# Graph layer with attention over sorted edges, gated experts and message passing

A Trainium2 kernel in raw Bass, and a series of changes to it. Each change is traced through the code, then its result is given.

The kernel runs one graph layer as a series of functions, each with a block in which every engine it uses has its own program and semaphores carry all order between engines. `first_pass` streams products through the tensor engine while the vector engine sorts edge keys; gpsimd then walks the sorted keys in chunks of `CH` = 128 columns, gathers each chunk, copies it to `rows_dram` and scatters segment ends into `end_id`. `attend` reads those rows in halves of 64 columns with two buffers each for keys, indices, gathered rows and sums, gathers table rows through gpsimd, runs scans on the vector engine and stores running sums to `sums_dram` through the sync engine. `second_pass` brings adjacency chunks into `NBUF` = 5 slots of `adj`, where the scalar and vector engines turn them into weights in place before the tensor engine multiplies them. The long loops are `Fori` loops, some with run-time trip counts, so the waits in them are written as multiples of the trip index.

## The inputs

The reference program's inputs, by name, type and shape:

~~~text
x: float32 [10000, 128]
adj: float32 [10000, 10000]
L0_gnn_item_feat: float32 [10000, 128]
L0_gnn_W_item: float32 [128, 128]
L0_gnn_b_item: float32 [128]
L0_gnn_W_user: float32 [128, 128]
L0_gnn_b_user: float32 [128]
L0_ffn_W_gat: float32 [128, 16]
L0_ffn_att_src: float32 [4, 4]
L0_ffn_att_dst: float32 [4, 4]
L0_ffn_b_gat: float32 [16]
L0_ffn_ln_gamma: float32 [16]
L0_ffn_ln_beta: float32 [16]
L0_ffn_W1: float32 [4, 128, 256]
L0_ffn_b1: float32 [4, 256]
L0_ffn_W2: float32 [4, 256, 128]
L0_ffn_b2: float32 [4, 128]
L0_ffn_edge_index: int32 [2, 524288]
L1_gnn_W: float32 [128, 128]
L1_gnn_B: float32 [128]
L1_ffn_gamma: float32 [128]
L1_ffn_beta: float32 [128]
L1_ffn_Wr: float32 [128, 8]
L1_ffn_br: float32 [8]
L1_ffn_W1: float32 [8, 128, 256]
L1_ffn_b1: float32 [8, 256]
L1_ffn_W2: float32 [8, 256, 128]
L1_ffn_b2: float32 [8, 128]
~~~

## The kernel

This version passes the check below. Parts that the changes do not touch are left out, as marked.

~~~python
import concourse.bass as bass
from concourse import mybir
from contextlib import ExitStack
F32 = mybir.dt.float32
I32 = mybir.dt.int32
ALU = mybir.AluOpType
ACT = mybir.ActivationFunctionType
AX = mybir.AxisListType
P = 128
N = 10000
D = 128
EPS = 1e-5
UB = 500
NUB = N // UB
NT = -(-N // P)
NPAD = NT * P
CT = 8
NCH = -(-NT // CT)
NBUF = 5
E = 524288
ROW = E // P
LOGP, LOGR = 7, 12
DST_SHIFT = 14
FIELD = (1 << DST_SHIFT) - 1
KEY_BASE = 0x30000000
CH = 128
HF = CH // 2
CHMAX = (E + N) // (P * CH) + 1
RMAX = CHMAX * CH
BIG = 1 << 20
NEG = -1e30
H0, C0 = 4, 4
HC = C0 + 1
NF = H0 * HC
TABW = NF + 2 * H0
STW = NF + H0
HID = 256
BLANK = RMAX * STW // 48
def keep(shared, sem):
    shared["used_sems"].append(sem)
    return sem
def pool_sem(nc, shared, name):
    return shared["stack"].enter_context(nc.semaphore(name))
def clear_semaphores(nc, shared):
    with nc.Block() as block:
        @block.gpsimd
        def _(pool):
            for sem in shared["used_sems"]:
                pool.sem_clear(sem)
    shared["used_sems"] = []
def hold(eng, sem, value, passed):
    eng.wait_ge(sem, value)
    eng.sem_inc(passed, 1)
# ... lines 54 to 65 left out
def prepare(nc, shared, x_t, item_t, edges, w_item_t, b_item, y0_dram):
    with ExitStack() as ctx:
        sb = lambda name, shape, dt=F32: ctx.enter_context(nc.sbuf_tensor(name, shape, dt))
        pb = lambda name, shape: ctx.enter_context(nc.psum_tensor(name, shape, F32))
        sem = lambda name: keep(shared, ctx.enter_context(nc.semaphore(name)))
# ... lines 71 to 102 left out
        counted, total_ready = sem("p_counted"), sem("p_total_ready")
        held = sem("p_held")
        zeroed, ids_stored = sem("p_zeroed"), sem("p_ids_stored")
        block = ctx.enter_context(nc.Block())
# ... lines 107 to 181 left out
        def _(act):
            with act.Fori(0, NUB) as b:
                hold(act, centred, b + 1, held)
                nc.scalar.activation(sq[:, bass.ds(b * UB, UB)], xc[:, bass.ds(b * UB, UB)], ACT.Square).then_inc(squared, 1)
            with act.Fori(0, NUB // 2) as i:
                nc.scalar.preload_act_table_set("natural_log_exp_and_others")
                for u in range(2):
                    hold(act, var_ready, 2 * i + u + 1, held)
                    nc.scalar.activation(sq[:, bass.ds((2 * i + u) * UB, UB)], var_ps[u][:, 0:UB], ACT.Ln,
                                         bias=s["eps"][:, 0:1]).then_inc(var_free, 1)
                    hold(act, var_free, 2 * i + u + 3, held)
                    nc.scalar.activation(sq[:, bass.ds((2 * i + u) * UB, UB)], sq[:, bass.ds((2 * i + u) * UB, UB)],
                                         ACT.Exp, scale=-0.5).then_inc(rstd_ready, 1)
# ... lines 195 to 241 left out
def first_pass(nc, shared, adj_t, w_user_t, b_user, y0_dram, r_dram, keys_dram, rows_dram, sums_dram):
    with ExitStack() as ctx:
        sb = lambda name, shape, dt=F32: ctx.enter_context(nc.sbuf_tensor(name, shape, dt))
        pb = lambda name, shape: ctx.enter_context(nc.psum_tensor(name, shape, F32))
        sem = lambda name: keep(shared, ctx.enter_context(nc.semaphore(name)))
# ... lines 247 to 251 left out
        b_u = sb("f_b_user", [P, 1])
        cur = sb("f_cur", [P, CH], I32)
        nxt = sb("f_nxt", [P, CH], I32)
        dst = sb("f_dst", [P, CH + 1], I32)
        same = sb("f_same", [P, CH], I32)
        target = sb("f_target", [P, CH], I32)
        place = sb("f_place", [P, CH], I32)
        row_cur = sb("f_row_cur", [P, 1], I32)
        row_nxt = sb("f_row_nxt", [P, 1], I32)
# ... lines 261 to 267 left out
        acc_free, acc_ready = sem("f_acc_free"), sem("f_acc_ready")
        r_stored = sem("f_r_stored")
        blank_made, blanks_stored = sem("f_blank_made"), pool_sem(nc, s, "f_blanks_stored")
        sorted_step = sem("f_sorted_step")
        unflipped = sem("f_unflipped")
        turned, turn_free = sem("f_turned"), sem("f_turn_free")
        place_made = sem("f_place_made")
        keys_stored = pool_sem(nc, s, "f_keys_stored")
        row_ready = sem("f_row_ready")
        chunk_in = pool_sem(nc, s, "f_chunk_in")
        ends_ready = sem("f_ends_ready")
        index_step = sem("f_index_step")
        rows_stored = pool_sem(nc, s, "f_rows_stored")
        ends_stored = pool_sem(nc, s, "f_ends_stored")
        held = sem("f_held")
        block = ctx.enter_context(nc.Block())
        K = [s["keys"][:, n, :].bitcast(F32) for n in range(4)]
        KI = [s["keys"][:, n, :] for n in range(4)]
# ... lines 286 to 366 left out
            pe.wait_ge(sorted_step, done_cols[20])
            turn(K[0], 128)
            turn(K[3], 136)
            with pe.Fori(14, NUB) as ub:
                products(ub, 0, NCH)
        @block.scalar
        def _(act):
            act.dma_start(w_user[:], w_user_t).then_inc(small_in, 16)
            act.dma_start(b_u[:], b_user).then_inc(small_in, 16)
            act.dma_start(y[:], y0_dram[:, 0:UB]).then_inc(y_in, 16)
            act.wait_ge(small_in, 32)
            def finish(ub, more):
                act.wait_ge(acc_ready, ub + 1)
                act.wait_ge(r_stored, 16 * ub)
                if more:
                    act.dma_start(y[:], y0_dram[:, bass.ds((ub + 1) * UB, UB)]).then_inc(y_in, 16)
                nc.scalar.activation(r[:], acc[:, 0:UB], ACT.Relu, bias=b_u[:, 0:1]).then_inc(acc_free, 1)
                act.wait_ge(acc_free, ub + 2)
                act.dma_start(r_dram[:, bass.ds(ub * UB, UB)], r[:]).then_inc(r_stored, 16)
            def unturn(dst, group, sign=None):
                for q in range(8):
                    act.wait_ge(turned, group + (q + 1))
                    if sign is None:
                        nc.scalar.copy(dst[:, q * 512:(q + 1) * 512], tp[q % 4][:]).then_inc(turn_free, 1)
                    else:
# ... lines 392 to 398 left out
                unturn(K[2], 16 * (k - 13) + 8, s["sign"][:, k - 12:k - 11] if k < 19 else None)
                finish(k - 8, True)
            unturn(K[0], 112)
            unturn(K[3], 120)
            with act.Fori(12, 14) as ub:
                finish(ub, True)
            unturn(K[1], 128)
            unturn(K[2], 136)
            with act.Fori(14, NUB - 1) as ub:
                finish(ub, True)
            finish(NUB - 1, False)
            act.wait_ge(r_stored, 16 * NUB)
        @block.vector
        def _(dve):
            steps = [0]
            def exchange(pairs):
                for lo_in, hi_in, lo_out, hi_out, up in pairs:
                    nc.vector.tensor_tensor(lo_out, lo_in, hi_in, ALU.min if up else ALU.max)
                    ins = nc.vector.tensor_tensor(hi_out, lo_in, hi_in, ALU.max if up else ALU.min)
                steps[0] += 1
                ins.then_inc(sorted_step, 1)
                dve.wait_ge(sorted_step, steps[0])
            def stage(bufs_in, bufs_out, b, k):
# ... lines 422 to 466 left out
            nc.vector.tensor_copy(row_cur[:], s["row_first"][:])
            nc.vector.tensor_scalar(row_nxt[:], s["row_first"][:], 1, None, ALU.add).then_inc(row_ready, 1)
            dve.wait_ge(place_made, 1)
            with dve.Fori(0, count) as i:
                dve.wait_ge(chunk_in, 32 * i + 32)
                nc.vector.tensor_scalar(row_cur[:], row_cur[:], 1, None, ALU.add)
                nc.vector.tensor_scalar(row_nxt[:], row_nxt[:], 1, None, ALU.add)
                nc.vector.tensor_scalar(dst[:, 0:CH], cur[:], DST_SHIFT, FIELD, ALU.logical_shift_right, ALU.bitwise_and)
                nc.vector.tensor_scalar(dst[:, CH:CH + 1], nxt[:, 0:1], DST_SHIFT, FIELD, ALU.logical_shift_right,
                                        ALU.bitwise_and).then_inc(index_step, 1)
                dve.wait_ge(index_step, 3 * i + 1)
                nc.vector.tensor_tensor(same[:], dst[:, 0:CH], dst[:, 1:CH + 1], ALU.is_equal).then_inc(index_step, 1)
                dve.wait_ge(index_step, 3 * i + 2)
                dve.wait_ge(ends_stored, i * (16 * CH))
                nc.vector.scalar_tensor_tensor(out=target[:], in0=same[:], scalar=float(BIG), in1=dst[:, 0:CH],
                                               op0=ALU.mult, op1=ALU.add)
                nc.vector.tensor_scalar(place[:], place[:], CH, None, ALU.add).then_inc(index_step, 1)
                dve.wait_ge(index_step, 3 * i + 3)
                dve.sem_inc(ends_ready, 1)
        @block.gpsimd
        def _(pool):
            nc.gpsimd.iota(place[:], [[1, CH]], base=-CH, channel_multiplier=RMAX).then_inc(place_made, 1)
            nc.gpsimd.memset(blank[:], 0.0).then_inc(blank_made, 1)
            pool.wait_ge(blank_made, 1)
            sums_flat = sums_dram.rearrange("(p c) f -> p (c f)", p=P)
            with pool.Fori(0, RMAX * STW // BLANK) as i:
                pool.dma_start(sums_flat[:, bass.ds(i * BLANK, BLANK)], blank[:]).then_inc(blanks_stored, 16)
            pool.wait_ge(blanks_stored, RMAX * STW // BLANK * 16)
            pool.wait_ge(sorted_step, done_rows[20])
            for half, n in ((0, 0), (1, 3)):
                pool.dma_start(keys_dram[half * E:(half + 1) * E].rearrange("(p j) -> p j", p=P), KI[n]).then_inc(keys_stored, 16)
            pool.wait_ge(keys_stored, 32)
            count = pool.value_load(s["chunks"][0:1, 0:1], min_val=1, max_val=CHMAX)
            by_chunk = keys_dram.rearrange("(n j) -> n j", j=CH)
            with pool.Fori(0, count) as i:
                hold(pool, index_step, 3 * i, held)
                pool.wait_ge(row_ready, 1)
                pool.indirect_dma_start(cur[:], None, by_chunk, bass.IndirectOffsetOnAxis(ap=row_cur[:, 0:1], axis=0)).then_inc(chunk_in, 16)
                pool.indirect_dma_start(nxt[:], None, by_chunk, bass.IndirectOffsetOnAxis(ap=row_nxt[:, 0:1], axis=0)).then_inc(chunk_in, 16)
                pool.wait_ge(chunk_in, 32 * i + 32)
                pool.dma_start(rows_dram[:, bass.ds(i * CH, CH)], cur[:]).then_inc(rows_stored, 16)
                hold(pool, ends_ready, i + 1, held)
                for j in range(CH):
                    pool.indirect_dma_start(s["end_id"], bass.IndirectOffsetOnAxis(ap=target[:, j:j + 1], axis=0),
                                            place[:, j:j + 1], None, bounds_check=N - 1, oob_is_err=False).then_inc(ends_stored, 16)
                hold(pool, rows_stored, 16 * i + 16, held)
            pool.dma_start(rows_dram[:, bass.ds(count * CH, CH)], cur[:]).then_inc(rows_stored, 16)
            hold(pool, rows_stored, 16 * count + 16, held)
            hold(pool, ends_stored, count * (16 * CH), held)
def layernorm(nc, shared, name, add=None, gamma=None, beta=None):
    with ExitStack() as ctx:
        sb = lambda what, shape, dt=F32: ctx.enter_context(nc.sbuf_tensor(f"{name}_{what}", shape, dt))
        pb = lambda what, shape: ctx.enter_context(nc.psum_tensor(f"{name}_{what}", shape, F32))
        sem = lambda what: keep(shared, ctx.enter_context(nc.semaphore(f"{name}_{what}")))
# ... lines 521 to 525 left out
        var_ps = [pb(f"var{u}", [P, 512]) for u in range(2)]
        held, add_in, gain_in, added = sem("held"), sem("add_in"), sem("gain_in"), sem("added")
        centred, squared, scaled, normed = sem("centred"), sem("squared"), sem("scaled"), sem("normed")
        mean_free, mean_ready, var_free, var_ready = sem("mean_free"), sem("mean_ready"), sem("var_free"), sem("var_ready")
# ... lines 530 to 533 left out
        def _(sp):
            if add is not None:
                sp.dma_start(x[:], s["x_in"]).then_inc(add_in, 16)
                sp.dma_start(y[:, 0:N], add).then_inc(add_in, 16)
                sp.wait_ge(add_in, 32)
            if gamma is not None:
                sp.dma_start(gain[:, 0:1], gamma).then_inc(gain_in, 16)
                sp.dma_start(gain[:, 1:2], beta).then_inc(gain_in, 16)
                sp.wait_ge(gain_in, 32)
# ... lines 543 to 560 left out
        def _(act):
            with act.Fori(0, NUB) as b:
                hold(act, centred, b + 1, held)
                nc.scalar.activation(at(sq, b), at(y, b), ACT.Square).then_inc(squared, 1)
            with act.Fori(0, NUB // 2) as i:
                nc.scalar.preload_act_table_set("natural_log_exp_and_others")
                for u in range(2):
                    b = 2 * i + u
                    hold(act, var_ready, b + 1, held)
                    nc.scalar.activation(at(sq, b), var_ps[u][:, 0:UB], ACT.Ln, bias=s["eps"][:, 0:1]).then_inc(var_free, 1)
                    hold(act, var_free, b + 3, held)
                    nc.scalar.activation(at(sq, b), at(sq, b), ACT.Exp, scale=-0.5).then_inc(rstd_ready, 1)
        @block.vector
# ... lines 574 to 599 left out
def node_table(nc, shared, w_gat, att_src, att_dst):
    with ExitStack() as ctx:
        sb = lambda name, shape, dt=F32: ctx.enter_context(nc.sbuf_tensor(name, shape, dt))
        pb = lambda name, shape: ctx.enter_context(nc.psum_tensor(name, shape, F32))
        sem = lambda name: keep(shared, ctx.enter_context(nc.semaphore(name)))
# ... lines 605 to 614 left out
        def _(sp):
            sp.dma_start(w[:], w_gat).then_inc(small_in, 16)
            for n, v in enumerate((att_src, att_dst)):
                sp.dma_start(att[:, n, :], v.to_broadcast([P, H0 * C0])).then_inc(small_in, 16)
            sp.wait_ge(table_ready, 1)
            sp.dma_start(s["table"].rearrange("(p t) f -> p (t f)", p=P), table[:].rearrange("p t f -> p (t f)")).then_inc(table_stored, 16)
            sp.wait_ge(table_stored, 16)
        @block.gpsimd
        def _(pool):
            for k in range(H0):
                ins = nc.gpsimd.memset(table[:, :, k * HC + C0:k * HC + HC], 1.0)
            ins.then_inc(padded, 1)
        @block.tensor
        def _(pe):
            pe.wait_ge(small_in, 48)
            by_tile = s["y"][:].rearrange("p (n t) -> p t n", t=NT)
            for t in range(NT):
                at = t % 32 * 16
                ins = nc.tensor.matmul(h_ps[:, t // 32, at:at + 16], by_tile[:, t, :], w[:], start=True, stop=True)
            ins.then_inc(h_ready, 1)
# ... lines 635 to 653 left out
                    ins = nc.vector.tensor_tensor(
                        prod[:, :, k * C0:(k + 1) * C0], heads[:, :, k, :],
                        att[:, n:n + 1, k * C0:(k + 1) * C0].to_broadcast([P, NT, C0]), ALU.mult)
                step(ins)
                step(nc.vector.tensor_reduce(table[:, :, NF + n * H0:NF + n * H0 + H0],
                                             prod[:].rearrange("p t (k c) -> p t k c", c=C0), AX.X, ALU.add))
            dve.sem_inc(table_ready, 1)
def attend(nc, shared, rows_dram, sums_dram):
    with ExitStack() as ctx:
        sb = lambda name, shape, dt=F32: ctx.enter_context(nc.sbuf_tensor(name, shape, dt))
        pb = lambda name, shape: ctx.enter_context(nc.psum_tensor(name, shape, F32))
        sem = lambda name: keep(shared, ctx.enter_context(nc.semaphore(name)))
        s = shared
        keys = [sb(f"a_keys{u}", [P, HF], I32) for u in range(2)]
        field = sb("a_field", [P, HF], I32)
        dst = sb("a_dst", [P, HF], I32)
        is_loop = sb("a_is_loop", [P, HF], I32)
        index = [sb(f"a_index{u}", [P, HF], I32) for u in range(2)]
        first = [sb(f"a_first{u}", [P, HF]) for u in range(2)]
        rest_ = [sb(f"a_rest{u}", [P, HF]) for u in range(2)]
        wall = [sb(f"a_wall{u}", [P, HF]) for u in range(2)]
        got = [sb(f"a_got{u}", [P, HF, TABW]) for u in range(2)]
        start = sb("a_start", [P, H0, HF])
# ... lines 677 to 695 left out
        place_f = sb("a_place_f", [P, 1])
        target_f = sb("a_target_f", [P, 1])
        place = sb("a_place", [P, 1], I32)
        target = sb("a_target", [P, 1], I32)
        ended = sb("a_ended", [P, STW])
        mix = sb("a_mix", [P, 6, NF])
        tr_ps = pb("a_tr", [P, 4, P])
        back_ps = pb("a_back", [P, 4, P])
        held = sem("a_held")
        keys_in = [sem(f"a_keys_in{u}") for u in range(2)]
        keys_used = sem("a_keys_used")
        row_in, row_ready, row_got_in, row_set = sem("a_row_in"), sem("a_row_ready"), pool_sem(nc, s, "a_row_got_in"), sem("a_row_set")
        index_ready, got_in, got_used = sem("a_index_ready"), [pool_sem(nc, s, f"a_got_in{u}") for u in range(2)], sem("a_got_used")
        prep_step, main_step = sem("a_prep_step"), sem("a_main_step")
        gaps_ready, weights_ready = sem("a_gaps_ready"), sem("a_weights_ready")
        sums_ready, sums_stored = sem("a_sums_ready"), [sem(f"a_sums_stored{u}") for u in range(2)]
        end_step, tails_ready, turned = sem("a_end_step"), sem("a_tails_ready"), sem("a_turned")
        gap_ready, gap_exp, carry_ready, carry_turned = sem("a_gap_ready"), sem("a_gap_exp"), sem("a_carry_ready"), sem("a_carry_turned")
        place_in, ended_in, mix_ready, mix_exp = pool_sem(nc, s, "a_place_in"), pool_sem(nc, s, "a_ended_in"), sem("a_mix_ready"), sem("a_mix_exp")
        last_in = sem("a_last_in")
        fixed, fixed_stored, edges_done = sem("a_fixed"), pool_sem(nc, s, "a_fixed_stored"), sem("a_edges_done")
        block = ctx.enter_context(nc.Block())
        sums_flat = sums_dram.rearrange("(p c) f -> p (c f)", p=P)
        @block.sync
        def _(sp):
            count = sp.value_load(s["chunks"][0:1, 0:1], min_val=1, max_val=CHMAX)
            sp.dma_start(row_key[:], rows_dram[:, 0:1], allow_slow_non_contiguous=True).then_inc(row_in, 16)
            for u in range(2):
                sp.dma_start(keys[u][:], rows_dram[:, u * HF:(u + 1) * HF]).then_inc(keys_in[u], 16)
            with sp.Fori(0, count) as i:
                for u in range(2):
                    sp.wait_ge(keys_used, 2 * i + u + 1)
                    sp.dma_start(keys[u][:], rows_dram[:, bass.ds((i + 1) * CH + u * HF, HF)]).then_inc(keys_in[u], 16)
                    sp.wait_ge(sums_ready, 2 * i + u + 1)
                    sp.dma_start(sums_flat[:, bass.ds((i * CH + u * HF) * STW, HF * STW)],
                                 sums[u][:].rearrange("p c f -> p (c f)")).then_inc(sums_stored[u], 16)
            sp.dma_start(last_key[:], rows_dram[:, bass.ds(count * CH - 1, 1)], allow_slow_non_contiguous=True).then_inc(last_in, 16)
            for u in range(2):
                hold(sp, sums_stored[u], 16 * count, held)
                hold(sp, keys_in[u], 16 * count + 16, held)
            sp.sem_inc(edges_done, 1)
        @block.gpsimd
        def _(pool):
            count = pool.value_load(s["chunks"][0:1, 0:1], min_val=1, max_val=CHMAX)
            pool.wait_ge(row_ready, 1)
            pool.indirect_dma_start(row_got[:], None, s["table"], bass.IndirectOffsetOnAxis(ap=row_index[:, 0:1], axis=0)).then_inc(row_got_in, 16)
            pool.sem_inc(got_used, 2)
            with pool.Fori(0, count) as i:
                for u in range(2):
                    hold(pool, index_ready, 2 * i + u + 1, held)
                    hold(pool, got_used, 2 * i + u + 1, held)
                    for j in range(HF):
                        pool.indirect_dma_start(got[u][:, j, :], None, s["table"],
                                                bass.IndirectOffsetOnAxis(ap=index[u][:, j:j + 1], axis=0)).then_inc(got_in[u], 16)
            pool.wait_ge(edges_done, 1)
            pool.indirect_dma_start(place[:], None, s["end_id"], bass.IndirectOffsetOnAxis(ap=row_index[:, 0:1], axis=0)).then_inc(place_in, 16)
            pool.wait_ge(place_in, 16)
            pool.indirect_dma_start(ended[:], None, sums_dram, bass.IndirectOffsetOnAxis(ap=place[:, 0:1], axis=0)).then_inc(ended_in, 16)
            pool.wait_ge(fixed, 1)
            pool.indirect_dma_start(sums_dram, bass.IndirectOffsetOnAxis(ap=target[:, 0:1], axis=0), ended[:], None,
                                    bounds_check=P * RMAX - 1, oob_is_err=False).then_inc(fixed_stored, 16)
            pool.wait_ge(fixed_stored, 16)
        @block.scalar
        def _(act):
            count = act.value_load(s["chunks"][0:1, 0:1], min_val=1, max_val=CHMAX)
            with act.Fori(0, count) as i:
                for u in range(2):
                    act.wait_ge(gaps_ready, 2 * i + u + 1)
                    nc.scalar.activation(weight[:], weight[:], ACT.Exp).then_inc(weights_ready, 1)
            act.wait_ge(gap_ready, 1)
            nc.scalar.activation(join[:, 5:7, :], join[:, 5:7, :], ACT.Exp).then_inc(gap_exp, 1)
            act.wait_ge(mix_ready, 1)
            nc.scalar.activation(mix[:, 1:3, :], mix[:, 1:3, :], ACT.Exp).then_inc(mix_exp, 1)
        @block.vector
        def _(dve):
            count = dve.value_load(s["chunks"][0:1, 0:1], min_val=1, max_val=CHMAX)
            steps = [0]
            def step(ins, sem):
                steps[0] += 1
                ins.then_inc(sem, 1)
                dve.wait_ge(sem, steps[0])
            dve.wait_ge(row_in, 16)
            step(nc.vector.tensor_scalar(row_dst[:], row_key[:], DST_SHIFT, FIELD, ALU.logical_shift_right, ALU.bitwise_and), row_set)
            step(nc.vector.tensor_scalar(row_index[:], row_dst[:], N - 1, None, ALU.min), row_set)
            dve.sem_inc(row_ready, 1)
            nc.vector.memset(top[1][:, :, HF:HF + 1], NEG)
            step(nc.vector.memset(sums[1][:, HF - 1, :], 0.0), row_set)
            dve.wait_ge(row_got_in, 16)
            step(nc.vector.tensor_copy(a_dst[1][:, :, HF - 1], row_got[:, NF + H0:TABW]), row_set)
            PREP, MAIN = 4, 9
            def prep(u, n):
# ... lines 787 to 798 left out
                done(nc.vector.scalar_tensor_tensor(out=dst[:], in0=dst[:], scalar=1, in1=is_loop[:], op0=ALU.add, op1=ALU.mult), 3)
                dve.sem_inc(held, 1)
                done(nc.vector.tensor_tensor(dst[:], dst[:], field[:], ALU.add), 4)
                nc.vector.tensor_scalar(index[u][:], dst[:], N - 1, None, ALU.min).then_inc(index_ready, 1)
                dve.wait_ge(index_ready, n + 1)
                dve.sem_inc(keys_used, 1)
            def halves(u, i):
# ... lines 806 to 809 left out
                def done(ins, k):
                    ins.then_inc(main_step, 1)
                    dve.wait_ge(main_step, at + k)
                dve.wait_ge(got_in[u], i * (16 * HF) + 16 * HF)
                nc.vector.tensor_copy(t[:, :, 0:1], top[before][:, :, HF:HF + 1])
                done(nc.vector.tensor_tensor(start[:], g[:, :, NF + H0:TABW].rearrange("p j k -> p k j"), each(first[u]), ALU.mult), 1)
# ... lines 816 to 824 left out
                nc.vector.tensor_tensor(weight[:, 1], score[:], t[:, :, 1:HF + 1], ALU.subtract)
                done(nc.vector.tensor_tensor(weight[:, 0], t[:, :, 0:HF], t[:, :, 1:HF + 1], ALU.subtract), 6)
                done(nc.vector.tensor_tensor(weight[:, 0], weight[:, 0], each(wall[u]), ALU.add), 7)
                dve.sem_inc(gaps_ready, 1)
                dve.wait_ge(weights_ready, n + 1)
                for k in range(H0):
                    ins = nc.vector.tensor_tensor(value[:, k * HC:(k + 1) * HC, :],
                                                  g[:, :, k * HC:(k + 1) * HC].rearrange("p j c -> p c j"),
                                                  weight[:, 1, k:k + 1, :].to_broadcast([P, HC, HF]), ALU.mult)
                done(ins, 8)
                dve.sem_inc(got_used, 1)
                dve.wait_ge(sums_stored[u], 16 * i)
                for f in range(NF):
                    nc.vector.tensor_tensor_scan(sums[u][:, :, f], weight[:, 0, f // HC, :], value[:, f, :],
                                                 sums[before][:, HF - 1, f:f + 1], ALU.mult, ALU.add)
                done(nc.vector.tensor_copy(sums[u][:, :, NF:STW], t[:, :, 1:HF + 1].rearrange("p k j -> p j k")), 9)
                dve.sem_inc(sums_ready, 1)
            prep(0, 0)
            with dve.Fori(0, count) as i:
                prep(1, 2 * i + 1)
                halves(0, i)
                prep(0, 2 * i + 2)
                halves(1, i)
# ... lines 848 to 865 left out
            S, M, T, F = (rows[:, n, :] for n in range(4))
            CONT, WHOLE, THROUGH, WALL, ON, RATIO, SHARE, PART = (join[:, n, :] for n in range(8))
# ... lines 868 to 886 left out
            step(nc.vector.tensor_copy(carry[:], back_ps[:, 0:3, 0:NF]))
            dve.wait_ge(place_in, 16)
            dve.wait_ge(ended_in, 16)
            for k in range(H0):
                nc.vector.tensor_scalar(mix[:, 0, k * HC:(k + 1) * HC], s["ones"][:, 0:HC], ended[:, NF + k:NF + k + 1], None, ALU.mult)
# ... lines 892 to 896 left out
            step(nc.vector.tensor_tensor(mix[:, 2, :], carry[:, 0, :], mix[:, 3, :], ALU.subtract))
            dve.sem_inc(mix_ready, 1)
            dve.wait_ge(mix_exp, 1)
            nc.vector.tensor_tensor(mix[:, 4, :], ended[:, 0:NF], mix[:, 1, :], ALU.mult)
            step(nc.vector.tensor_tensor(mix[:, 5, :], carry[:, 1, :], mix[:, 2, :], ALU.mult))
            nc.vector.tensor_tensor(ended[:, 0:NF], mix[:, 4, :], mix[:, 5, :], ALU.add)
            step(nc.vector.tensor_copy(ended[:, NF:STW], mix[:, 3, :].rearrange("p (k c) -> p k c", c=HC)[:, :, 0]))
            dve.sem_inc(fixed, 1)
        @block.tensor
        def _(pe):
            pe.wait_ge(tails_ready, 1)
            for n in range(4):
                ins = nc.tensor.transpose(tr_ps[0:NF, n, :], tail[:, n, :], s["ident"][:])
            ins.then_inc(turned, 1)
            pe.wait_ge(carry_ready, 1)
            for n, v in enumerate((run_top[:, 0:P], run_sum[:, 0:P], join[:, 2, :])):
                ins = nc.tensor.transpose(back_ps[:, n, 0:NF], v, s["ident"][0:NF, 0:NF])
            ins.then_inc(carry_turned, 1)
# ... lines 915 to 952 left out
def graph_gates(nc, shared, sums_dram, b_gat, ln_gamma, ln_beta):
    with ExitStack() as ctx:
        sb = lambda name, shape, dt=F32: ctx.enter_context(nc.sbuf_tensor(name, shape, dt))
        pb = lambda name, shape: ctx.enter_context(nc.psum_tensor(name, shape, F32))
        sem = lambda name: keep(shared, ctx.enter_context(nc.semaphore(name)))
        s = shared
        Q = H0 * C0
# ... lines 960 to 971 left out
        gate_ps = [pb(f"g_ps{u}", [P, 512]) for u in range(2)]
        ends_in, got_in, rows_in = sem("g_ends_in"), pool_sem(nc, s, "g_got_in"), sem("g_rows_in")
        step_done, var_ready, rooted = sem("g_step"), sem("g_var_ready"), sem("g_rooted")
        raised, exp_done, gates_ready = sem("g_raised"), sem("g_exp_done"), sem("g_gates_ready")
# ... lines 976 to 978 left out
        def _(sp):
            sp.dma_start(ends[:], s["end_id"].rearrange("(p t) o -> p (t o)", p=P)).then_inc(ends_in, 16)
            for n, v in enumerate((b_gat, ln_gamma, ln_beta)):
                sp.dma_start(rows[:, n, :], v.to_broadcast([P, Q])).then_inc(rows_in, 16)
        @block.gpsimd
        def _(pool):
            pool.wait_ge(ends_in, 16)
            for t in range(NT):
                pool.indirect_dma_start(got[:, t, :], None, sums_dram,
                                        bass.IndirectOffsetOnAxis(ap=ends[:, t:t + 1], axis=0)).then_inc(got_in, 16)
        @block.vector
        def _(dve):
# ... lines 991 to 996 left out
            per_node = lambda v: v[:].rearrange("p (t o) -> p t o", o=1).to_broadcast([P, NT, Q])
            dve.wait_ge(got_in, 16 * NT)
            dve.wait_ge(rows_in, 48)
            heads = got[:, :, 0:NF].rearrange("p t (k c) -> p t k c", c=HC)
# ... lines 1001 to 1027 left out
        def _(act):
            act.wait_ge(var_ready, 1)
            nc.scalar.activation(var[:], var[:], ACT.Sqrt).then_inc(rooted, 1)
            act.wait_ge(raised, 1)
            nc.scalar.activation(gate[:], gate[:], ACT.Exp).then_inc(exp_done, 1)
            turn_gates_act(nc, act, s, C0, gate_ps, bank_free, bank_ready)
        @block.tensor
        def _(pe):
            turn_gates_pe(nc, pe, s, gate, C0, gate_ps, gates_ready, bank_free, bank_ready)
def routed_gates(nc, shared, w_r, b_r):
    with ExitStack() as ctx:
        sb = lambda name, shape, dt=F32: ctx.enter_context(nc.sbuf_tensor(name, shape, dt))
        pb = lambda name, shape: ctx.enter_context(nc.psum_tensor(name, shape, F32))
        sem = lambda name: keep(shared, ctx.enter_context(nc.semaphore(name)))
        s = shared
        E_ = 8
# ... lines 1044 to 1058 left out
        def _(sp):
            sp.dma_start(w[:], w_r).then_inc(w_in, 16)
            sp.dma_start(bias[:], b_r.to_broadcast([P, E_])).then_inc(w_in, 16)
        @block.tensor
        def _(pe):
            pe.wait_ge(w_in, 32)
            by_tile = s["y"][:].rearrange("p (n t) -> p t n", t=NT)
            for t in range(NT):
                ins = nc.tensor.matmul(score_ps[:, t // 64, t % 64 * E_:t % 64 * E_ + E_], by_tile[:, t, :], w[:],
                                       start=True, stop=True)
            ins.then_inc(score_ready, 1)
            turn_gates_pe(nc, pe, s, gate, E_, gate_ps, gates_ready, bank_free, bank_ready)
        @block.scalar
        def _(act):
            act.wait_ge(raised, 1)
            nc.scalar.activation(gate[:], gate[:], ACT.Exp).then_inc(exp_done, 1)
            turn_gates_act(nc, act, s, E_, gate_ps, bank_free, bank_ready)
# ... lines 1076 to 1095 left out
def experts(nc, shared, name, E_, w1_d, b1_d, w2_d, b2_d, out):
    with ExitStack() as ctx:
        sb = lambda what, shape, dt=F32: ctx.enter_context(nc.sbuf_tensor(f"{name}_{what}", shape, dt))
        pb = lambda what, shape: ctx.enter_context(nc.psum_tensor(f"{name}_{what}", shape, F32))
        sem = lambda what: keep(shared, ctx.enter_context(nc.semaphore(f"{name}_{what}")))
# ... lines 1101 to 1109 left out
        acc = [pb(f"acc{u}", [P, 512]) for u in range(2)]
        held = sem("held")
        w_in = sem("w_in")
        up_ready, up_free, gate_free = sem("up_ready"), sem("up_free"), sem("gate_free")
# ... lines 1114 to 1118 left out
        def _(sp):
            sp.dma_start(w1[:].rearrange("p e h -> p (e h)"), w1_d).then_inc(w_in, 16)
            sp.dma_start(b1[:].rearrange("p e h -> p (e h)"), b1_d).then_inc(w_in, 16)
            sp.dma_start(w2[:].rearrange("p e h d -> p (e h d)"), w2_d).then_inc(w_in, 16)
            sp.dma_start(b2[:], b2_d).then_inc(w_in, 16)
            if out is not None:
                with sp.Fori(0, NUB) as b:
                    sp.wait_ge(acc_free, b + 3)
                    sp.dma_start(out[:, bass.ds(b * UB, UB)], at(x, b)).then_inc(stored, 16)
                sp.wait_ge(stored, 16 * NUB)
# ... lines 1129 to 1158 left out
        def _(act):
            act.wait_ge(w_in, 64)
            act.sem_inc(hid_free, 2)
            with act.Fori(0, NUB) as b:
                for e in range(E_):
                    n = b * E_ + e
                    act.wait_ge(up_ready, n + 1)
                    act.wait_ge(hid_free, n + 1)
                    for h in range(2):
                        ins = nc.scalar.activation(hid[e % 2][:, h, :], up_ps[e % 2][:, h, 0:UB], ACT.Gelu, bias=b1[:, e, h:h + 1])
                    ins.then_inc(hid_ready, 1)
                    act.wait_ge(hid_ready, n + 1)
                    act.sem_inc(up_free, 1)
        @block.vector
        def _(dve):
            with dve.Fori(0, NUB // 2) as i:
                for u in range(2):
                    b = 2 * i + u
                    for e in range(E_):
                        n = b * E_ + e
                        dve.wait_ge(hid_ready, n + 1)
                        for h in range(2):
                            ins = nc.vector.tensor_tensor(hid[e % 2][:, h, :], hid[e % 2][:, h, :], gate_ps[e % 2][:, 0:UB], ALU.mult)
                        ins.then_inc(hid_scaled, 1)
                        dve.wait_ge(hid_scaled, n + 1)
                        dve.sem_inc(gate_free, 1)
                    dve.wait_ge(acc_ready, b + 1)
                    nc.vector.tensor_tensor(at(x, b), at(x, b), acc[u][:, 0:UB], ALU.add).then_inc(acc_free, 1)
def second_pass(nc, shared, adj_t, w_msg, b_msg):
    with ExitStack() as ctx:
        sb = lambda name, shape, dt=F32: ctx.enter_context(nc.sbuf_tensor(name, shape, dt))
        pb = lambda name, shape: ctx.enter_context(nc.psum_tensor(name, shape, F32))
        sem = lambda name: keep(shared, ctx.enter_context(nc.semaphore(name)))
# ... lines 1192 to 1203 left out
        adj_used, acc_free, acc_ready = sem("m_adj_used"), sem("m_acc_free"), sem("m_acc_ready")
        logged, inverted, squared, raised, weighted = (sem("m_logged"), sem("m_inverted"), sem("m_squared"),
                                                       sem("m_raised"), sem("m_weighted"))
        block = ctx.enter_context(nc.Block())
# ... lines 1208 to 1226 left out
        def _(pe):
            pe.wait_ge(w_in, 32)
            pe.sem_inc(msg_free, 2)
            pe.sem_inc(acc_free, 1)
            for t in range(NT):
                g, q = divmod(t, 4)
                if q == 0:
                    pe.wait_ge(msg_free, g + 1)
                nc.tensor.matmul(msg_ps[g % 2][:, q * D:(q + 1) * D], y[:, t * P:(t + 1) * P], w[:], start=True, stop=False)
                ins = nc.tensor.matmul(msg_ps[g % 2][:, q * D:(q + 1) * D], s["ones"][0:1, :], b_row[:], start=False, stop=True)
                if q == 3 or t == NT - 1:
                    ins.then_inc(msg_ready, 1)
            pe.wait_ge(msg_free, -(-NT // 4) + 2)
            with pe.Fori(0, NUB) as ub:
                pe.wait_ge(acc_free, ub + 1)
                for c in range(NCH):
                    pe.wait_ge(weighted, NCH * ub + (c + 1))
                    for k in range(min(CT, NT - c * CT)):
                        ins = nc.tensor.matmul(acc[:, 0:UB], msg[:, c * CT + k, :], adj[:, c % NBUF, k * UB:(k + 1) * UB],
                                               start=(c == 0 and k == 0), stop=(c * CT + k == NT - 1))
                    ins.then_inc(adj_used, 1)
                pe.wait_ge(adj_used, NCH * ub + NCH)
                pe.sem_inc(acc_ready, 1)
        @block.scalar
        def _(act):
            for g in range(-(-NT // 4)):
                n = min(4, NT - 4 * g)
                act.wait_ge(msg_ready, g + 1)
                nc.scalar.copy(msg[:, 4 * g:4 * g + n, :].rearrange("p t d -> p (t d)"), msg_ps[g % 2][:, 0:n * D]).then_inc(msg_free, 1)
            act.wait_ge(msg_free, -(-NT // 4) + 2)
            def invert(ub, c, at_least):
                n, v = width(c), inv[c % 2]
                act.wait_ge(adj_in[c % NBUF], 32 * ub + 16 * (c // NBUF + 1))
                if at_least is not None:
                    act.wait_ge(weighted, at_least)
                nc.scalar.activation(v[:, 0:n], adj[:, c % NBUF, 0:n], ACT.Ln, bias=s["tiny"][:, 0:1]).then_inc(logged, 1)
                act.wait_ge(logged, NCH * ub + (c + 1))
                nc.scalar.activation(v[:, 0:n], v[:, 0:n], ACT.Exp, scale=-1.0).then_inc(inverted, 1)
            def raise_(ub, c):
                n, v = width(c), inv[c % 2]
                act.wait_ge(squared, NCH * ub + (c + 1))
                nc.scalar.activation(v[:, 0:n], v[:, 0:n], ACT.Exp, bias=s["minus2"][:, 0:1], scale=-2.0).then_inc(raised, 1)
            nc.scalar.preload_act_table_set("natural_log_exp_and_others")
            invert(0, 0, None)
            with act.Fori(0, NUB - 1) as ub:
                nc.scalar.preload_act_table_set("natural_log_exp_and_others")
# ... lines 1273 to 1284 left out
        def _(dve):
            def square(ub, c):
                n, v = width(c), inv[c % 2]
                dve.wait_ge(inverted, NCH * ub + (c + 1))
                nc.vector.scalar_tensor_tensor(out=v[:, 0:n], in0=v[:, 0:n], scalar=-2.0, in1=v[:, 0:n],
                                               op0=ALU.add, op1=ALU.mult).then_inc(squared, 1)
            def weigh(ub, c):
                n, v = width(c), inv[c % 2]
                dve.wait_ge(raised, NCH * ub + (c + 1))
                r = adj[:, c % NBUF, 0:n]
                nc.vector.scalar_tensor_tensor(out=r, in0=r, scalar=1.0, in1=v[:, 0:n], op0=ALU.is_lt, op1=ALU.mult).then_inc(weighted, 1)
            def gather(ub):
                dve.wait_ge(acc_ready, ub + 1)
                nc.vector.tensor_tensor(x[:, bass.ds(ub * UB, UB)], x[:, bass.ds(ub * UB, UB)], acc[:, 0:UB], ALU.add).then_inc(acc_free, 1)
            square(0, 0)
            with dve.Fori(0, NUB - 1) as ub:
                for c in range(NCH):
                    if c < NCH - 1:
                        square(ub, c + 1)
                    else:
                        square(ub + 1, 0)
                    weigh(ub, c)
                gather(ub)
            ub = NUB - 1
            for c in range(NCH):
                if c < NCH - 1:
# ... lines 1311 to 1313 left out
def layer_kernel(nc, a, out, stop=99):
    with ExitStack() as ctx:
        dram = lambda name, shape, dt=F32: nc.dram_tensor(name, shape, dt).ap()
        y0_dram = dram("d_y0", [P, N])
        r_dram = dram("d_r", [P, N])
        keys_dram = dram("d_keys", [2 * E], I32)
        rows_dram = dram("d_rows", [P, RMAX + CH], I32)
        sums_dram = dram("d_sums", [P * RMAX, STW])
        sb = lambda name, shape, dt=F32: ctx.enter_context(nc.sbuf_tensor(name, shape, dt))
# ... lines 1323 to 1330 left out
        with ExitStack() as early:
            shared["keys"] = early.enter_context(nc.sbuf_tensor("keys", [P, 4, ROW], I32))
            shared["h"] = early.enter_context(nc.sbuf_tensor("h_items", [P, NT, D], F32))
# ... lines 1334 to 1348 left out
        with ExitStack() as late:
            shared["gates"] = late.enter_context(nc.sbuf_tensor("gates0", [8, NPAD], F32))
# ... lines 1351 to 1357 left out
        with ExitStack() as late:
            shared["gates"] = late.enter_context(nc.sbuf_tensor("gates1", [8, NPAD], F32))
# ... lines 1360 to 1389 left out
def kernel(**inputs):
# ... lines 1391 to 1395 left out
    aps = {k: nc.dram_tensor(k, v.shape, mybir.dt.from_np(v.dtype), kind="ExternalInput").ap() for k, v in arrays.items()}
    out = nc.dram_tensor("out_t", (D, N), F32, kind="ExternalOutput").ap()
# ... lines 1398 to 1401 left out
~~~

## The check

Each version is built for the chip and then run in the instruction-level simulator with its race detector on. The run must end, and the outputs must be finite and agree with the reference within bounds. A version can fail by a data race (a PSUM bank conflict among them), a semaphore race, a deadlock, NaN or inf, wrong values, a read of memory that it has not written, or a refusal by the build. The simulator fills memory that was never written with NaN and refuses most reads of bytes that still belong to an earlier tile.

## Change 1, to the kernel above

This one passes the check and is taken as given; a later change starts from it.

~~~diff
--- before.py
+++ after.py
@@ -375,9 +375,10 @@
             act.dma_start(b_u[:], b_user).then_inc(small_in, 16)
             act.dma_start(y[:], y0_dram[:, 0:UB]).then_inc(y_in, 16)
             act.wait_ge(small_in, 32)
+            act.sem_inc(r_stored, 16)
             def finish(ub, more):
                 act.wait_ge(acc_ready, ub + 1)
-                act.wait_ge(r_stored, 16 * ub)
+                act.wait_ge(r_stored, 16 * ub + 16)
                 if more:
                     act.dma_start(y[:], y0_dram[:, bass.ds((ub + 1) * UB, UB)]).then_inc(y_in, 16)
                 nc.scalar.activation(r[:], acc[:, 0:UB], ACT.Relu, bias=b_u[:, 0:1]).then_inc(acc_free, 1)
@@ -407,7 +408,7 @@
             with act.Fori(14, NUB - 1) as ub:
                 finish(ub, True)
             finish(NUB - 1, False)
-            act.wait_ge(r_stored, 16 * NUB)
+            act.wait_ge(r_stored, 16 * NUB + 16)
         @block.vector
         def _(dve):
             steps = [0]
@@ -477,12 +478,13 @@
                 dve.wait_ge(index_step, 3 * i + 1)
                 nc.vector.tensor_tensor(same[:], dst[:, 0:CH], dst[:, 1:CH + 1], ALU.is_equal).then_inc(index_step, 1)
                 dve.wait_ge(index_step, 3 * i + 2)
-                dve.wait_ge(ends_stored, i * (16 * CH))
                 nc.vector.scalar_tensor_tensor(out=target[:], in0=same[:], scalar=float(BIG), in1=dst[:, 0:CH],
                                                op0=ALU.mult, op1=ALU.add)
                 nc.vector.tensor_scalar(place[:], place[:], CH, None, ALU.add).then_inc(index_step, 1)
                 dve.wait_ge(index_step, 3 * i + 3)
                 dve.sem_inc(ends_ready, 1)
+                dve.wait_ge(ends_stored, i * (16 * CH) + 16 * CH)
+                dve.sem_inc(row_ready, 1)
         @block.gpsimd
         def _(pool):
             nc.gpsimd.iota(place[:], [[1, CH]], base=-CH, channel_multiplier=RMAX).then_inc(place_made, 1)
@@ -499,8 +501,7 @@
             count = pool.value_load(s["chunks"][0:1, 0:1], min_val=1, max_val=CHMAX)
             by_chunk = keys_dram.rearrange("(n j) -> n j", j=CH)
             with pool.Fori(0, count) as i:
-                hold(pool, index_step, 3 * i, held)
-                pool.wait_ge(row_ready, 1)
+                hold(pool, row_ready, i + 1, held)
                 pool.indirect_dma_start(cur[:], None, by_chunk, bass.IndirectOffsetOnAxis(ap=row_cur[:, 0:1], axis=0)).then_inc(chunk_in, 16)
                 pool.indirect_dma_start(nxt[:], None, by_chunk, bass.IndirectOffsetOnAxis(ap=row_nxt[:, 0:1], axis=0)).then_inc(chunk_in, 16)
                 pool.wait_ge(chunk_in, 32 * i + 32)
@@ -722,6 +723,7 @@
             sp.dma_start(row_key[:], rows_dram[:, 0:1], allow_slow_non_contiguous=True).then_inc(row_in, 16)
             for u in range(2):
                 sp.dma_start(keys[u][:], rows_dram[:, u * HF:(u + 1) * HF]).then_inc(keys_in[u], 16)
+                sp.sem_inc(sums_stored[u], 16)
             with sp.Fori(0, count) as i:
                 for u in range(2):
                     sp.wait_ge(keys_used, 2 * i + u + 1)
@@ -833,7 +835,7 @@
                                                   weight[:, 1, k:k + 1, :].to_broadcast([P, HC, HF]), ALU.mult)
                 done(ins, 8)
                 dve.sem_inc(got_used, 1)
-                dve.wait_ge(sums_stored[u], 16 * i)
+                dve.wait_ge(sums_stored[u], 16 * i + 16)
                 for f in range(NF):
                     nc.vector.tensor_tensor_scan(sums[u][:, :, f], weight[:, 0, f // HC, :], value[:, f, :],
                                                  sums[before][:, HF - 1, f:f + 1], ALU.mult, ALU.add)
@@ -1240,7 +1242,7 @@
             with pe.Fori(0, NUB) as ub:
                 pe.wait_ge(acc_free, ub + 1)
                 for c in range(NCH):
-                    pe.wait_ge(weighted, NCH * ub + (c + 1))
+                    pe.wait_ge(weighted, NCH * ub + (c + 2))
                     for k in range(min(CT, NT - c * CT)):
                         ins = nc.tensor.matmul(acc[:, 0:UB], msg[:, c * CT + k, :], adj[:, c % NBUF, k * UB:(k + 1) * UB],
                                                start=(c == 0 and k == 0), stop=(c * CT + k == NT - 1))
@@ -1258,7 +1260,7 @@
                 n, v = width(c), inv[c % 2]
                 act.wait_ge(adj_in[c % NBUF], 32 * ub + 16 * (c // NBUF + 1))
                 if at_least is not None:
-                    act.wait_ge(weighted, at_least)
+                    act.wait_ge(weighted, at_least + 1)
                 nc.scalar.activation(v[:, 0:n], adj[:, c % NBUF, 0:n], ACT.Ln, bias=s["tiny"][:, 0:1]).then_inc(logged, 1)
                 act.wait_ge(logged, NCH * ub + (c + 1))
                 nc.scalar.activation(v[:, 0:n], v[:, 0:n], ACT.Exp, scale=-1.0).then_inc(inverted, 1)
@@ -1296,6 +1298,7 @@
             def gather(ub):
                 dve.wait_ge(acc_ready, ub + 1)
                 nc.vector.tensor_tensor(x[:, bass.ds(ub * UB, UB)], x[:, bass.ds(ub * UB, UB)], acc[:, 0:UB], ALU.add).then_inc(acc_free, 1)
+            dve.sem_inc(weighted, 1)
             square(0, 0)
             with dve.Fori(0, NUB - 1) as ub:
                 for c in range(NCH):
~~~

## Change 2, on top of change 1

~~~diff
--- before.py
+++ after.py
@@ -733,7 +733,7 @@
                                  sums[u][:].rearrange("p c f -> p (c f)")).then_inc(sums_stored[u], 16)
             sp.dma_start(last_key[:], rows_dram[:, bass.ds(count * CH - 1, 1)], allow_slow_non_contiguous=True).then_inc(last_in, 16)
             for u in range(2):
-                hold(sp, sums_stored[u], 16 * count, held)
+                hold(sp, sums_stored[u], 16 * count + 16, held)
                 hold(sp, keys_in[u], 16 * count + 16, held)
             sp.sem_inc(edges_done, 1)
         @block.gpsimd
~~~

The change raises by 16 the count of `sums_stored[u]` for which the sync engine holds before it increments `edges_done`. Two things are to be checked: whether that count is reached only once the last store of `sums[u]` into `sums_dram` has landed, and whether the early `sem_inc` on `sums_stored[u]` agrees with the vector engine's wait for `16 * i + 16`.

`sp.sem_inc(sums_stored[u], 16)` runs once for each `u` ahead of the loop, and the `Fori` then issues `count` stores of `sums[u]`, each adding 16. The semaphore ends at 16 * count + 16, and the new hold asks for exactly that total. The Trainium skill, on DMA, says that a completion increment is made of single steps from engines that finish independently, and that only the full count means the data landed. At the total no step is missing, so the last store is in `sums_dram`. All `count` stores are issued before the hold, so it can be met, and `sp.sem_inc(edges_done, 1)` follows it.

When `halves(u, i)` reaches `dve.wait_ge(sums_stored[u], 16 * i + 16)`, trips 0 to i - 1 account for i stores of `sums[u]`. The store of trip i stands behind `sp.wait_ge(sums_ready, 2 * i + u + 1)`, which is met only after these scans. The largest possible value is 16 + 16 * i, the one awaited, so every earlier store has landed. On trip 0 the early increment alone supplies the 16.

Verdict: it passes the check.

Result: the version passed the check.

## Change 3, to the kernel above

~~~diff
--- before.py
+++ after.py
@@ -477,7 +477,6 @@
                 dve.wait_ge(index_step, 3 * i + 1)
                 nc.vector.tensor_tensor(same[:], dst[:, 0:CH], dst[:, 1:CH + 1], ALU.is_equal).then_inc(index_step, 1)
                 dve.wait_ge(index_step, 3 * i + 2)
-                dve.wait_ge(ends_stored, i * (16 * CH))
                 nc.vector.scalar_tensor_tensor(out=target[:], in0=same[:], scalar=float(BIG), in1=dst[:, 0:CH],
                                                op0=ALU.mult, op1=ALU.add)
                 nc.vector.tensor_scalar(place[:], place[:], CH, None, ALU.add).then_inc(index_step, 1)
~~~

The change removes the vector engine's wait on `ends_stored` ahead of the writes to `target` and `place` in `first_pass`. Two things are to be checked: whether all of the previous chunk's indirect DMAs have finished with `target` when `scalar_tensor_tensor` rewrites it, and whether they have finished reading `place` when `tensor_scalar` adds `CH` to it.

In trip i - 1 gpsimd issues `CH` = 128 scatters with offsets from `target[:, j:j + 1]`; it issues trip i's gathers into `cur` and `nxt` after them. The Trainium skill, on DMA, says that gpsimd DMAs have one queue with descriptors made by Q7 cores, that all 16 engines post each completion, and that a later descriptor's completion proves earlier ones on that engine's queue have finished reading. The vector engine opens trip i with `dve.wait_ge(chunk_in, 32 * i + 32)`. Two gathers a trip add 16 each, so this is the full count through trip i. The earlier scatters were generated before those gathers, so their offsets in `target` have been read when `scalar_tensor_tensor` runs.

`place[:, j:j + 1]` is the scatters' source. Finished reading is all that adding `CH` to it requires, and the same wait on `chunk_in` proves it on all 16 engines. Writes to `end_id` touch neither buffer, and `hold(pool, ends_stored, count * (16 * CH), held)` collects them at the end. Trip 0 has no previous chunk.

Verdict: it passes the check.

Result: the version passed the check.

## Change 4, to the kernel above

~~~diff
--- before.py
+++ after.py
@@ -483,6 +483,8 @@
                 nc.vector.tensor_scalar(place[:], place[:], CH, None, ALU.add).then_inc(index_step, 1)
                 dve.wait_ge(index_step, 3 * i + 3)
                 dve.sem_inc(ends_ready, 1)
+                dve.wait_ge(ends_stored, i * (16 * CH) + 16 * CH)
+                dve.sem_inc(row_ready, 1)
         @block.gpsimd
         def _(pool):
             nc.gpsimd.iota(place[:], [[1, CH]], base=-CH, channel_multiplier=RMAX).then_inc(place_made, 1)
~~~

The change makes the vector engine end each chunk in `first_pass` by waiting for that chunk's `ends_stored` count and then incrementing `row_ready`. Two things are to be checked: whether the gpsimd engine can issue all `CH` indirect DMAs of the chunk while the vector engine waits, and whether further increments of `row_ready` leave the gpsimd wait for 1 and the order set by `index_step` sound.

`dve.sem_inc(ends_ready, 1)` stands just before the new wait, so `hold(pool, ends_ready, i + 1, held)` can be met while the vector engine is stopped. The loop over `j` behind it issues 128 scatters with no wait between them, and each adds 16 to `ends_stored`: 2048 a chunk. The new wait asks for (i + 1) * 2048, exactly what trips 0 to i supply, and the scatters of trip i + 1 need a further `ends_ready`. Gpsimd needs nothing more from the vector engine before its 128 issues are done, so the wait ends.

`row_ready` reaches 1 with the first `tensor_scalar` on `row_nxt` and only rises after that, so `pool.wait_ge(row_ready, 1)` stays met. The new lines leave `index_step` at three increments a trip. At 3 * i the additions to `row_cur` and `row_nxt` of the previous trip are done, because they precede that trip's three increments on a queue the Trainium skill, on PSUM, calls strict FIFO. The next additions stand behind `dve.wait_ge(chunk_in, 32 * i + 32)`, after the gathers that use those rows have landed.

Verdict: it passes the check.

Result: the version passed the check.

## Change 5, on top of change 2

~~~diff
--- before.py
+++ after.py
@@ -1242,7 +1242,7 @@
             with pe.Fori(0, NUB) as ub:
                 pe.wait_ge(acc_free, ub + 1)
                 for c in range(NCH):
-                    pe.wait_ge(weighted, NCH * ub + (c + 2))
+                    pe.wait_ge(weighted, NCH * ub + (c + 1))
                     for k in range(min(CT, NT - c * CT)):
                         ins = nc.tensor.matmul(acc[:, 0:UB], msg[:, c * CT + k, :], adj[:, c % NBUF, k * UB:(k + 1) * UB],
                                                start=(c == 0 and k == 0), stop=(c * CT + k == NT - 1))
~~~

The change lowers by one the count of `weighted` for which the tensor engine waits before each group of matmuls in `second_pass`, leaving the early `sem_inc` in place. Two things are to be checked: whether `weigh` has finished with `adj[:, c % NBUF]` when the matmuls of group `c` read it, and whether `adj_used` rises only once that slot is free to be refilled.

`dve.sem_inc(weighted, 1)` stands before `square(0, 0)`, and each `weigh` adds one more. Before `weigh(ub, c)` runs, `weighted` is therefore 1 + NCH * ub + c, with `NCH` = 10. The changed wait asks for NCH * ub + (c + 1), which is the same number, so the matmuls of group c may start before their own `weigh`.

At ub = 0 and c = 0 the wait is for 1, and the early increment meets it with no adjacency data behind it. The scalar engine's `act.wait_ge(adj_in[c % NBUF], 32 * ub + 16 * (c // NBUF + 1))` asks for 16 on slot 0, and only `weigh(0, 0)`, through `inverted`, `squared` and `raised`, would pass that order on to `weighted`. The tensor engine's other waits before that group, `w_in`, `msg_free` and `acc_free`, concern message weights, messages and the accumulator. The first matmul of group 0 thus reads `adj[:, 0, ...]` unordered with the load that fills the slot.

`ins.then_inc(adj_used, 1)` marks the end of the group's reads. It can now rise while `weigh` has yet to rewrite that slot, a second fault met only after the first read has raced.

Verdict: it fails with a data race.

Result: the version failed with a data race.

~~~text
RaceCondition: Single-core race (core 0)
READ(m_adj) without proper synchronization with prior op WRITE(m_adj) that updates m_adj_in0 to 16, but this READ only waited on m_adj_in0 >= 0. The prior op is SDMA packets on HWDGE queue of SP (qSPDynamicHW) engines 0,1,2,3,4,5,6,7,8,9,10,11,12,13,14,15 (#285 on engine 0).
Prior Instruction I-6700 :  SP DMACopy out=[dt.float32@m_adj_set:[[20000, 128], [1, 4000]]] in=[dt.float32@adj_t_set:[[39500, 128], [1, 4000]]] queue=qSPDynamicHW mode=Copy oob_is_err=True cce_op=AluOpType.bypass single_packet=False ant_dge_precooked=True  update:S[m_adj_in0]+=16
[cut]
~~~
